# Two-chunk batching of the transpose, high/low split and state-reset path in the LIF kernel, with the matching PSUM, scratch-buffer and semaphore changes

A Trainium2 kernel in raw Bass, reviewed for correctness before it was run.

## The reference

~~~python
import numpy as np
import jax
import jax.numpy as jnp
def _softmax(x, axis=-1):
    return jax.nn.softmax(x, axis=axis)
def _gelu(x):
    return jax.nn.gelu(x, approximate=True)
def _silu(x):
    return jax.nn.silu(x)
def _sigmoid(x):
    return jax.nn.sigmoid(x)
def _layernorm(x, axis=-1, eps=1e-5):
    m = jnp.mean(x, axis=axis, keepdims=True)
    v = jnp.var(x, axis=axis, keepdims=True)
    return (x - m) / jnp.sqrt(v + eps)
def _scatter_add(tgt, idx, src, axis=0):
    return tgt.at[idx].add(src)
def _segment_sum(src, seg, n):
    return jax.ops.segment_sum(src, seg, n)
kernel_name = 'mk_conv_preact_d1_conv_nchw8_9882b9'
def setup_inputs(seed: int = 0):
    np.random.seed(seed)
    _w = jnp.asarray
    def _rec_inputs():
        import jax
        import jax.numpy as jnp
        _gk = jax.random.key(seed)
        x = -0.000125 + 0.9999 * jax.random.normal(jax.random.fold_in(_gk, 1), (32, 8, 256, 512), jnp.float32)
        return x
    x = _rec_inputs()
    def _L0_conv_setup():
        import jax, jax.numpy as jnp
        import numpy as np
        T, B, N, D = (32, 8, 256, 512)
        TAU = 2.0
        VTH = 1.0
        ALPHA = 4.0
        def _spike(v):
            s = jax.nn.sigmoid(ALPHA * v)
            return s + jax.lax.stop_gradient((v > 0).astype(v.dtype) - s)
        key = jax.random.key(seed)
        k0, k1, k2 = jax.random.split(key, 3)
        scale = 1.0 / np.sqrt(D)
        return {'x': jax.random.normal(k0, (T, B, N, D), jnp.float32), 'tr_mx': jnp.zeros((B, N, D), jnp.float32), 'W_lif': jax.random.normal(k1, (D, D), jnp.float32) * scale, 'b_lif': jnp.zeros((D,), jnp.float32), 'W_rec': jax.random.normal(k2, (D, D), jnp.float32) * scale, 'b_rec': jnp.zeros((D,), jnp.float32)}
    _L0_conv_all = _L0_conv_setup()
    _L0_conv_in = {k: v for k, v in _L0_conv_all.items() if k in ('tr_mx', 'W_lif', 'b_lif', 'W_rec', 'b_rec', )}
    del _L0_conv_all
    return {
        "x": x,
        "L0_conv_tr_mx": _L0_conv_in["tr_mx"],
        "L0_conv_W_lif": _L0_conv_in["W_lif"],
        "L0_conv_b_lif": _L0_conv_in["b_lif"],
        "L0_conv_W_rec": _L0_conv_in["W_rec"],
        "L0_conv_b_rec": _L0_conv_in["b_rec"],
    }
def reference(x, L0_conv_tr_mx, L0_conv_W_lif, L0_conv_b_lif, L0_conv_W_rec, L0_conv_b_rec):
    import jax
    import jax.numpy as jnp
    def _L0_conv_ref(x, tr_mx, W_lif, b_lif, W_rec, b_rec):
        import jax, jax.numpy as jnp
        import numpy as np
        T, B, N, D = (32, 8, 256, 512)
        TAU = 2.0
        VTH = 1.0
        ALPHA = 4.0
        def _spike(v):
            s = jax.nn.sigmoid(ALPHA * v)
            return s + jax.lax.stop_gradient((v > 0).astype(v.dtype) - s)
        inp = jnp.einsum('tbnd,de->tbne', x, W_lif) + b_lif
        def step(mem, i_t):
            mem = mem + (i_t - mem) / TAU
            sp = _spike(mem - VTH)
            mem = mem * (1.0 - sp)
            return (mem, sp)
        _, sp_seq = jax.lax.scan(step, tr_mx, inp)
        g = x * (1.0 - sp_seq)
        rec_x = jnp.einsum('tbnd,dp->tbnp', g, W_rec) + b_rec
        return rec_x
    def _gn(v, G=4, eps=1e-5):
        B_, C_, H_, W_ = v.shape
        g = v.reshape(B_, G, C_ // G, H_, W_)
        m = jnp.mean(g, axis=(2, 3, 4), keepdims=True)
        s = jnp.var(g, axis=(2, 3, 4), keepdims=True)
        return ((g - m) / jnp.sqrt(s + eps)).reshape(v.shape)
    def _ln_c(v, eps=1e-6):
        m = jnp.mean(v, axis=1, keepdims=True)
        s = jnp.var(v, axis=1, keepdims=True)
        return (v - m) / jnp.sqrt(s + eps)
    def _ln_t(v, eps=1e-5):
        m = jnp.mean(v, axis=-1, keepdims=True)
        s = jnp.var(v, axis=-1, keepdims=True)
        return (v - m) / jnp.sqrt(s + eps)
    def _to_tokens(v):
        B_, C_, H_, W_ = v.shape
        return v.reshape(B_, C_, H_ * W_).transpose(0, 2, 1)
    def _from_tokens(t, like):
        B_, C_, H_, W_ = like.shape
        return t.transpose(0, 2, 1).reshape(B_, C_, H_, W_)
    x = x + _L0_conv_ref(_gn(x), L0_conv_tr_mx, L0_conv_W_lif, L0_conv_b_lif, L0_conv_W_rec, L0_conv_b_rec)
    return x
_drawn_inputs = setup_inputs
def setup_inputs(seed=0):
    import zlib
    import numpy as np
    out = dict(_drawn_inputs(seed))
    spreads = {'L0_conv_tr_mx': (0.0, 0.587), 'L0_conv_b_lif': (0.0, 0.1), 'L0_conv_b_rec': (0.0, 0.1)}
    factors = {}
    for name, (base, spread) in spreads.items():
        noise = np.random.default_rng([zlib.crc32(name.encode()), seed]).standard_normal(out[name].shape)
        drawn = base * np.exp(spread * noise) if base else spread * noise
        out[name] = jnp.asarray(drawn.astype(out[name].dtype))
    for name, factor in factors.items():
        out[name] = (out[name] * factor).astype(out[name].dtype)
    return out
~~~

## The kernel before

This version passed the check below.

~~~python
from contextlib import ExitStack
import concourse.bass as bass
from concourse import mybir
P = 128
QUAD = 32
BANK = 512
def lif_block(nc: bass.Bass, x, tr_mx, w_lif, b_lif, w_rec, b_rec, out):
    f32 = mybir.dt.float32
    f32r = mybir.dt.float32r
    bf16 = mybir.dt.bfloat16
    ALU = mybir.AluOpType
    ACT = mybir.ActivationFunctionType
    T, B, N, D = x.shape
    GROUPS = 4
    R = B // GROUPS * N
    TPP = R // P
    C = D // P
    Q = P // QUAD
    M = R // QUAD
    S = T * GROUPS
    EPS = 1e-5
    SLOTS = 4
    AHEAD_BLK = 4
    AHEAD_NAT = 2
    BLK_INC = 16 * Q
    assert R == BANK and D == BANK and TPP == C == Q == GROUPS == SLOTS == 4
    x_rows = x.rearrange("t b n d -> (t b n) d")
    x_blk = x_rows.rearrange("(s m i) (q f) -> s q i m f", m=M, i=QUAD, q=Q)
    x_nat = x_rows.rearrange("(s j p) d -> s p j d", p=P, j=TPP)
    out_nat = out.rearrange("t b n d -> (t b n) d").rearrange("(s j p) d -> s p j d", p=P, j=TPP)
    mem_blk = tr_mx.rearrange("b n d -> (b n) d").rearrange("(g m i) (q f) -> g q i m f", m=M, i=QUAD, q=Q)
    w_lif_rows = w_lif.rearrange("(q c i) e -> q i c e", q=Q, i=QUAD)
    w_rec_rows = w_rec.rearrange("(q c i) e -> q i c e", q=Q, i=QUAD)
    b_lif_rows = b_lif.rearrange("(q c i) -> q i c", q=Q, i=QUAD)
    with ExitStack() as ctx:
        def sb(name, shape, dt=f32):
            return ctx.enter_context(nc.sbuf_tensor(name, shape, dt))
        def pb(name):
            return ctx.enter_context(nc.psum_tensor(name, [P, BANK], f32))
        def sem(name):
            return ctx.enter_context(nc.semaphore(name))
        blk_ring = [sb(f"blk_ring{i}", [P, M, P]) for i in range(SLOTS)]
        nat_ring = [sb(f"nat_ring{i}", [P, TPP, D]) for i in range(SLOTS)]
        unused = sb("unused", [P, M * P], bf16)
        xT = [sb(f"xT{i}", [P, 2, C, R], f32r) for i in range(2)]
        gated = [sb(f"gated{i}", [P, 2, C, R], f32r) for i in range(2)]
        state = [sb(f"state{g}", [P, C, R]) for g in range(GROUPS)]
        u_buf = [sb(f"u{i}", [P, R]) for i in range(2)]
        wl = sb("wl", [P, 2, C, D], f32r)
        wr = sb("wr", [P, 2, C, D], f32r)
        b_rec_bc = sb("b_rec_bc", [P, D])
        b_lif_col = sb("b_lif_col", [P, C])
        averaging = sb("averaging", [P, P])
        minus_half = sb("minus_half", [P, 2])
        sums = sb("sums", [P, 2])
        squares = sb("squares", [P, 2])
        neg_mean = sb("neg_mean", [P, 2])
        var_eps = sb("var_eps", [P, 2])
        rstd = sb("rstd", [P, 2])
        shift = sb("shift", [P, 2])
        raw_w_lif, raw_w_rec = state[3], state[2]
        TB = 3
        xT_ps = [pb(f"xT_ps{i}") for i in range(TB)]
        y_ps = [pb(f"y_ps{i}") for i in range(2)]
        r_ps = [pb(f"r_ps{i}") for i in range(2)]
        stat_ps = pb("stat_ps")
        blk_loaded = [sem(f"blk_loaded{i}") for i in range(SLOTS)]
        nat_loaded = [sem(f"nat_loaded{i}") for i in range(SLOTS)]
        out_stored = [sem(f"out_stored{i}") for i in range(SLOTS)]
        w_lif_loaded = sem("w_lif_loaded")
        w_rec_loaded = sem("w_rec_loaded")
        b_lif_loaded = sem("b_lif_loaded")
        b_rec_loaded = sem("b_rec_loaded")
        mem_loaded = [sem(f"mem_loaded{g}") for g in range(GROUPS)]
        averaging_ready = sem("averaging_ready")
        half_ready = sem("half_ready")
        wl_hi_ready = sem("wl_hi_ready")
        wl_ready = sem("wl_ready")
        wr_hi_ready = sem("wr_hi_ready")
        wr_ready = sem("wr_ready")
        mem_transposed = sem("mem_transposed")
        sum_ready = sem("sum_ready")
        mean_ready = sem("mean_ready")
        neg_mean_ready = sem("neg_mean_ready")
        var_ready = sem("var_ready")
        var_eps_ready = sem("var_eps_ready")
        rstd_ready = sem("rstd_ready")
        shift_ready = sem("shift_ready")
        squares_ready = sem("squares_ready")
        xn_ready = sem("xn_ready")
        chunk_transposed = sem("chunk_transposed")
        hi_ready = sem("hi_ready")
        lo_ready = sem("lo_ready")
        y_ready = sem("y_ready")
        u_ready = sem("u_ready")
        gated_ready = sem("gated_ready")
        reset_done = sem("reset_done")
        state_ready = sem("state_ready")
        residual_ready = sem("residual_ready")
        r_ready = sem("r_ready")
        out_ready = sem("out_ready")
        block = ctx.enter_context(nc.Block())
        LOOP_FIRST = 4
        LOOPS = (S - AHEAD_BLK - LOOP_FIRST) // SLOTS
        LOOP_END = LOOPS * SLOTS
        LAST_Q = S - LOOP_END
        def has(b, q, d):
            return not isinstance(b, int) or 0 <= b + q + d < S
        def starts_pair(b, q):
            return q % 2 == 0 and has(b, q, 2)
        def means_after(b, q):
            return 0 if has(b, q, -1) else 2
        def variances_after(b, q):
            return 2 if has(b, q, -1) else 3
        def dma_count(b, q, inc=16):
            return b * (inc // SLOTS) + inc * (q // SLOTS + 1)
        @block.sync
        def _(sp):
            def load_blk(b, q):
                for h in range(Q):
                    sp.dma_start(blk_ring[q % SLOTS][h * QUAD:(h + 1) * QUAD],
                                 x_blk[b + q, h]).then_inc(blk_loaded[q % SLOTS], 16)
            def load_nat(b, q):
                sp.dma_start(nat_ring[q % SLOTS][:], x_nat[b + q]).then_inc(nat_loaded[q % SLOTS], 16)
            def replace_blk(b, q):
                sp.wait_ge(chunk_transposed, (b + q - AHEAD_BLK) * C + C)
                load_blk(b, q)
            def first_nat(q):
                sp.wait_ge(mem_transposed, (q + 1) * C)
                load_nat(0, q)
            def store(b, q):
                sp.wait_ge(out_ready, (b + q + 1) * TPP)
                sp.dma_start(out_nat[b + q], nat_ring[q % SLOTS][:]).then_inc(out_stored[q % SLOTS], 16)
            def step(b, q):
                if has(b, q, AHEAD_BLK):
                    replace_blk(b, q + AHEAD_BLK)
                if has(b, q, AHEAD_NAT):
                    sp.wait_ge(out_stored[(q + AHEAD_NAT) % SLOTS], dma_count(b, q + AHEAD_NAT - SLOTS))
                    load_nat(b, q + AHEAD_NAT)
                store(b, q - 1)
            load_blk(0, 0)
            for h in range(Q):
                sp.dma_start(raw_w_lif[h * QUAD:(h + 1) * QUAD], w_lif_rows[h]).then_inc(w_lif_loaded, 16)
            load_blk(0, 1)
            for h in range(Q):
                sp.dma_start(b_lif_col[h * QUAD:(h + 1) * QUAD], b_lif_rows[h],
                             allow_slow_non_contiguous=True).then_inc(b_lif_loaded, 16)
            for g in range(GROUPS):
                for h in range(Q):
                    sp.dma_start(nat_ring[g][h * QUAD:(h + 1) * QUAD].rearrange("p j d -> p (j d)").rearrange("p (m f) -> p m f", m=M),
                                 mem_blk[g, h]).then_inc(mem_loaded[g], 16)
                if g == 0:
                    sp.dma_start(b_rec_bc[:], b_rec.partition_broadcast(P)).then_inc(b_rec_loaded, 16)
                    for h in range(Q):
                        sp.dma_start(raw_w_rec[h * QUAD:(h + 1) * QUAD], w_rec_rows[h]).then_inc(w_rec_loaded, 16)
                    load_blk(0, 2)
                    load_blk(0, 3)
            first_nat(0)
            first_nat(1)
            replace_blk(0, 4)
            replace_blk(0, 5)
            first_nat(2)
            store(0, 0)
            step(0, 2)
            first_nat(3)
            step(0, 3)
            with sp.Fori(0, LOOPS) as i:
                for q in range(LOOP_FIRST, LOOP_FIRST + SLOTS):
                    step(i * SLOTS, q)
            for q in range(LOOP_FIRST, LAST_Q + 1):
                step(LOOP_END, q)
            for i in range(SLOTS):
                sp.wait_ge(out_stored[i], 16 * (S // SLOTS))
        @block.gpsimd
        def _(pool):
            nc.gpsimd.memset(averaging[:], 1.0 / (R * D)).then_inc(averaging_ready, 1)
            nc.gpsimd.memset(minus_half[:], -0.5).then_inc(half_ready, 1)
            pool.wait_ge(half_ready, 1)
            def scales(b, q, n=2):
                cols = slice(q % 2, q % 2 + n)
                pool.wait_ge(var_eps_ready, b + q + n)
                nc.gpsimd.tensor_tensor(rstd[:, cols], var_eps[:, cols], minus_half[:, cols], ALU.pow).then_inc(rstd_ready, n)
                pool.wait_ge(rstd_ready, b + q + n)
                nc.gpsimd.tensor_tensor(shift[:, cols], neg_mean[:, cols], rstd[:, cols], ALU.mult).then_inc(shift_ready, n)
            def add_bias(b, q, j):
                if j == 0:
                    pool.wait_ge(nat_loaded[q % SLOTS], dma_count(b, q))
                rows = nat_ring[q % SLOTS][:, j, :]
                nc.gpsimd.tensor_tensor(rows, rows, b_rec_bc[:], ALU.add).then_inc(residual_ready, 1)
            def step(b, q):
                if starts_pair(b, q):
                    scales(b, q + 2)
                if has(b, q, 1):
                    for j in range(TPP):
                        add_bias(b, q + 1, j)
            for q in range(2):
                scales(0, q, 1)
            for k in range(C):
                pool.wait_ge(wr_hi_ready, k + 1)
                nc.gpsimd.tensor_tensor(wr[:, 1, k, :], raw_w_rec[:, k, :], wr[:, 0, k, :].bitcast(f32),
                                        ALU.subtract).then_inc(wr_ready, 1)
            pool.wait_ge(b_rec_loaded, 16)
            for j in range(TPP):
                add_bias(0, 0, j)
            for q in range(LOOP_FIRST):
                step(0, q)
            with pool.Fori(0, LOOPS) as i:
                for q in range(LOOP_FIRST, LOOP_FIRST + SLOTS):
                    step(i * SLOTS, q)
            for q in range(LOOP_FIRST, LAST_Q + 1):
                step(LOOP_END, q)
        @block.scalar
        def _(act):
            def hi_part(b, q, c):
                act.wait_ge(chunk_transposed, (b + q) * C + c + 1)
                nc.scalar.activation(xT[q % 2][:, 0, c, :], xT_ps[c % TB][:], ACT.Copy).then_inc(hi_ready, 1)
            def total(b, q, n=2):
                act.wait_ge(blk_loaded[q % SLOTS], dma_count(b, q, BLK_INC))
                if has(b, q, -1):
                    act.wait_ge(sum_ready if q % 2 and n == 2 else squares_ready, b + q)
                nc.scalar.activation(unused[:], blk_ring[q % SLOTS][:].rearrange("p m f -> p (m f)"), ACT.Copy,
                                     accum_out=sums[:, q % 2:q % 2 + 1]).then_inc(sum_ready, 1)
            def negate_means(b, q, n=2):
                cols = slice(q % 2, q % 2 + n)
                act.wait_ge(mean_ready, b + q + n)
                nc.scalar.activation(neg_mean[:, cols], stat_ps[:, cols], ACT.Copy, scale=-1.0).then_inc(neg_mean_ready, n)
            def deviations(b, q, n=2):
                if n == 1 or q % 2 == 0:
                    act.wait_ge(neg_mean_ready, b + q + n)
                else:
                    act.wait_ge(squares_ready, b + q)
                nc.scalar.activation(unused[:], blk_ring[q % SLOTS][:].rearrange("p m f -> p (m f)"), ACT.Square,
                                     bias=neg_mean[:, q % 2:q % 2 + 1],
                                     accum_out=squares[:, q % 2:q % 2 + 1]).then_inc(squares_ready, 1)
            def normalise(b, q, n=2):
                act.wait_ge(shift_ready, b + q + 1 if n == 1 else b + q - q % 2 + 2)
                slot = blk_ring[q % SLOTS]
                nc.scalar.activation(slot[:], slot[:], ACT.Identity, bias=shift[:, q % 2:q % 2 + 1],
                                     scale=rstd[:, q % 2:q % 2 + 1]).then_inc(xn_ready, 1)
            def halve(b, q, e):
                act.wait_ge(reset_done, (b + q) * C + e + 1)
                st = state[q % GROUPS][:, e, :]
                nc.scalar.activation(st, st, ACT.Identity, bias=b_lif_col[:, e:e + 1], scale=0.5).then_inc(state_ready, 1)
            def first_state(g):
                for e in range(C):
                    act.wait_ge(mem_transposed, g * C + e + 1)
                    st = state[g][:, e, :]
                    nc.scalar.activation(st, st, ACT.Identity, bias=b_lif_col[:, e:e + 1]).then_inc(state_ready, 1)
            def halves(b, q):
                for e in range(C):
                    halve(b, q, e)
            def step(b, q, after_first_states=True):
                if starts_pair(b, q):
                    total(b, q + 2)
                    total(b, q + 3)
                    negate_means(b, q + 2)
                    deviations(b, q + 2)
                    deviations(b, q + 3)
                if has(b, q, 1):
                    if has(b, q, -1):
                        act.wait_ge(gated_ready, (b + q) * C)
                    for c in range(C):
                        hi_part(b, q + 1, c)
                if after_first_states:
                    halves(b, q - 1)
                else:
                    first_state(q + 1)
                if has(b, q, 2):
                    normalise(b, q + 2)
            total(0, 0, 1)
            negate_means(0, 0, 1)
            deviations(0, 0, 1)
            normalise(0, 0, 1)
            total(0, 1, 1)
            negate_means(0, 1, 1)
            deviations(0, 1, 1)
            for c in range(C):
                hi_part(0, 0, c)
            normalise(0, 1, 1)
            act.wait_ge(b_lif_loaded, 16 * Q)
            first_state(0)
            for q in range(GROUPS - 1):
                step(0, q, after_first_states=False)
            for q in range(GROUPS - 2):
                halves(0, q)
            step(0, GROUPS - 1)
            with act.Fori(0, LOOPS) as i:
                for q in range(LOOP_FIRST, LOOP_FIRST + SLOTS):
                    step(i * SLOTS, q)
            for q in range(LOOP_FIRST, LAST_Q + 1):
                step(LOOP_END, q)
        @block.vector
        def _(dve):
            def split_w_lif(chunks):
                dve.wait_ge(w_lif_loaded, 16 * Q)
                for k in chunks:
                    raw = raw_w_lif[:, k, :].rearrange("p (q c i) -> p q c i", q=Q, i=QUAD)
                    hi, lo = (wl[:, part, k, :].rearrange("p (c q i) -> p q c i", q=Q, i=QUAD) for part in range(2))
                    nc.vector.tensor_copy(hi, raw).then_inc(wl_hi_ready, 1)
                    dve.wait_ge(wl_hi_ready, k + 1)
                    nc.vector.tensor_tensor(lo, raw, hi.bitcast(f32), ALU.subtract).then_inc(wl_ready, 1)
            def transpose_chunk(b, q, c):
                if c == 0:
                    dve.wait_ge(xn_ready, b + q + 1)
                if c == TB:
                    dve.wait_ge(lo_ready, (b + q) * C + 1)
                elif c == 0 and has(b, q, -1):
                    dve.wait_ge(lo_ready, (b + q) * C)
                nc.vector.transpose(xT_ps[c % TB][:], blk_ring[q % SLOTS][:, :, c * QUAD:(c + 1) * QUAD]
                                    ).then_inc(chunk_transposed, 1)
            def transpose_mem(g):
                dve.wait_ge(mem_loaded[g], 16 * Q)
                if g == 2:
                    dve.wait_ge(wr_ready, C)
                if g == 3:
                    dve.wait_ge(wl_ready, C)
                blocked = nat_ring[g][:].rearrange("p j d -> p (j d)").rearrange("p (m f) -> p m f", m=M)
                for c in range(C):
                    nc.vector.transpose(state[g][:, c, :], blocked[:, :, c * QUAD:(c + 1) * QUAD]).then_inc(mem_transposed, 1)
            def lo_part(b, q, c):
                dve.wait_ge(hi_ready, (b + q) * C + c + 1)
                nc.vector.tensor_tensor(xT[q % 2][:, 1, c, :], xT_ps[c % TB][:], xT[q % 2][:, 0, c, :].bitcast(f32),
                                        ALU.subtract).then_inc(lo_ready, 1)
            def spike(b, q, e):
                n = (b + q) * C + e + 1
                u, st = u_buf[e % 2], state[q % GROUPS][:, e, :]
                dve.wait_ge(y_ready, n)
                dve.wait_ge(state_ready, n)
                nc.vector.tensor_tensor(u[:], y_ps[e % 2][:], st, ALU.add).then_inc(u_ready, 1)
                dve.wait_ge(u_ready, n)
                nc.vector.scalar_tensor_tensor(gated[q % 2][:, :, e, :], u[:].unsqueeze(1).broadcast_to([P, 2, R]), 2.0,
                                               xT[q % 2][:, :, e, :].bitcast(f32), ALU.is_le, ALU.mult).then_inc(gated_ready, 1)
                nc.vector.scalar_tensor_tensor(st, u[:], 2.0, u[:], ALU.is_le, ALU.mult).then_inc(reset_done, 1)
            def output(b, q, j):
                dve.wait_ge(r_ready, (b + q) * TPP + j + 1)
                dve.wait_ge(residual_ready, (b + q) * TPP + j + 1)
                rows = nat_ring[q % SLOTS][:, j, :]
                nc.vector.tensor_tensor(rows, r_ps[j % 2][:], rows, ALU.add).then_inc(out_ready, 1)
            def add_eps(b, q, n=2):
                dve.wait_ge(var_ready, b + q + n)
                nc.vector.tensor_scalar(var_eps[:, q % 2:q % 2 + n], stat_ps[:, 2 + q % 2:2 + q % 2 + n], EPS, None,
                                        ALU.add).then_inc(var_eps_ready, n)
            def step(b, q):
                for part in range(4):
                    if has(b, q, 0):
                        spike(b, q, part)
                    if has(b, q, 1) and part == 1:
                        transpose_chunk(b, q + 1, 0)
                        transpose_chunk(b, q + 1, 1)
                        transpose_chunk(b, q + 1, 2)
                    if has(b, q, -1):
                        output(b, q - 1, part)
                    if has(b, q, 1) and part == 1:
                        lo_part(b, q + 1, 0)
                        transpose_chunk(b, q + 1, 3)
                        lo_part(b, q + 1, 1)
                    if has(b, q, 1) and part == 2:
                        lo_part(b, q + 1, 2)
                        lo_part(b, q + 1, 3)
                    if starts_pair(b, q) and part == variances_after(b, q):
                        add_eps(b, q + 2)
                    if isinstance(b, int) and b + q + 1 < GROUPS and part == 0:
                        transpose_mem(q + 1)
            split_w_lif(range(0, 2))
            add_eps(0, 0, 1)
            split_w_lif(range(2, C))
            for c in range(TB):
                transpose_chunk(0, 0, c)
            add_eps(0, 1, 1)
            for c in range(C):
                lo_part(0, 0, c)
                if c == 0:
                    transpose_chunk(0, 0, TB)
            transpose_mem(0)
            dve.wait_ge(w_rec_loaded, 16 * Q)
            for k in range(C):
                nc.vector.tensor_copy(wr[:, 0, k, :], raw_w_rec[:, k, :]).then_inc(wr_hi_ready, 1)
            for q in range(LOOP_FIRST):
                step(0, q)
            with dve.Fori(0, LOOPS) as i:
                for q in range(LOOP_FIRST, LOOP_FIRST + SLOTS):
                    step(i * SLOTS, q)
            for q in range(LOOP_FIRST, LAST_Q + 1):
                step(LOOP_END, q)
        @block.tensor
        def _(pe):
            def means(b, q, n=2):
                pe.wait_ge(sum_ready, b + q + n)
                if has(b, q, -1):
                    pe.wait_ge(var_eps_ready, b + q)
                cols = slice(q % 2, q % 2 + n)
                nc.tensor.matmul(stat_ps[:, cols], averaging[:], sums[:, cols], start=True, stop=True).then_inc(mean_ready, n)
            def variances(b, q, n=2):
                pe.wait_ge(squares_ready, b + q + n)
                nc.tensor.matmul(stat_ps[:, 2 + q % 2:2 + q % 2 + n], averaging[:], squares[:, q % 2:q % 2 + n],
                                 start=True, stop=True).then_inc(var_ready, n)
            def lif_product(b, q, e):
                if has(b, q, -1) or e >= 2:
                    pe.wait_ge(u_ready, (b + q) * C + e - 1)
                hi, lo = xT[q % 2][:, 0], xT[q % 2][:, 1]
                cols = slice(e * P, (e + 1) * P)
                for k in range(C):
                    if e == 0:
                        pe.wait_ge(lo_ready, (b + q) * C + k + 1)
                    nc.tensor.matmul(y_ps[e % 2][:], wl[:, 1, k, cols], hi[:, k, :], start=k == 0, stop=False)
                    nc.tensor.matmul(y_ps[e % 2][:], wl[:, 0, k, cols], lo[:, k, :], start=False, stop=False)
                    last = nc.tensor.matmul(y_ps[e % 2][:], wl[:, 0, k, cols], hi[:, k, :], start=False, stop=k == C - 1)
                last.then_inc(y_ready, 1)
            def rec_product(b, q, j):
                if j == 0:
                    pe.wait_ge(gated_ready, (b + q) * C + C)
                if has(b, q, -1) or j >= 2:
                    pe.wait_ge(out_ready, (b + q) * TPP + j - 1)
                hi, lo = gated[q % 2][:, 0], gated[q % 2][:, 1]
                cols = slice(j * P, (j + 1) * P)
                for k in range(C):
                    nc.tensor.matmul(r_ps[j % 2][:], lo[:, k, cols], wr[:, 0, k, :], start=k == 0, stop=False)
                    nc.tensor.matmul(r_ps[j % 2][:], hi[:, k, cols], wr[:, 1, k, :], start=False, stop=False)
                    last = nc.tensor.matmul(r_ps[j % 2][:], hi[:, k, cols], wr[:, 0, k, :], start=False, stop=k == C - 1)
                last.then_inc(r_ready, 1)
            def step(b, q):
                for part in range(4):
                    if has(b, q, 0):
                        lif_product(b, q, part)
                    if has(b, q, -1):
                        rec_product(b, q - 1, part)
                    if starts_pair(b, q) and part == means_after(b, q):
                        means(b, q + 2)
                    if starts_pair(b, q) and part == variances_after(b, q):
                        variances(b, q + 2)
            pe.wait_ge(averaging_ready, 1)
            for q in range(2):
                means(0, q, 1)
                variances(0, q, 1)
            pe.wait_ge(wl_ready, C)
            step(0, 0)
            pe.wait_ge(wr_ready, C)
            for q in range(1, LOOP_FIRST):
                step(0, q)
            with pe.Fori(0, LOOPS) as i:
                for q in range(LOOP_FIRST, LOOP_FIRST + SLOTS):
                    step(i * SLOTS, q)
            for q in range(LOOP_FIRST, LAST_Q + 1):
                step(LOOP_END, q)
_INS = ["x", "L0_conv_tr_mx", "L0_conv_W_lif", "L0_conv_b_lif", "L0_conv_W_rec", "L0_conv_b_rec"]
def kernel(**inputs):
    import numpy as _np
    import concourse.bacc as _bacc
    from concourse import mybir as _mybir
    from concourse.bass_utils import run_bass_kernel_spmd as _run
    nc = _bacc.Bacc("TRN2", target_bir_lowering=False, num_devices=1)
    arrays, args = {}, []
    for name in _INS:
        a = _np.ascontiguousarray(inputs[name])
        arrays[f"in_{name}_dram"] = a
        args.append(nc.dram_tensor(f"in_{name}_dram", a.shape, _mybir.dt.from_np(a.dtype), kind="ExternalInput").ap())
    out_shape = arrays["in_x_dram"].shape
    args.append(nc.dram_tensor("out_0_dram", out_shape, _mybir.dt.float32, kind="ExternalOutput").ap())
    lif_block(nc, *args)
    r = _run(nc, [arrays], core_ids=[0])
    return r.results[0]["out_0_dram"]
~~~

## The change

The change halves the number of transpose, high/low split and state-reset instructions on the Vector and Scalar engines by handling two 128-column chunks per instruction. A single VectorE transpose fills a two-bank PSUM tensor, and one ScalarE copy and one VectorE subtract split it into high and low parts. The state reset runs once per pair of LIF chunks over a joint `u` buffer. Semaphores advance by 2 per batched instruction, and a wait on `reset_done` protects the shared `u` buffer from being overwritten too early.

~~~diff
--- before.py
+++ after.py
@@ -34,19 +34,19 @@
     b_lif_rows = b_lif.rearrange("(q c i) -> q i c", q=Q, i=QUAD)
     with ExitStack() as ctx:
         def sb(name, shape, dt=f32):
             return ctx.enter_context(nc.sbuf_tensor(name, shape, dt))
-        def pb(name):
-            return ctx.enter_context(nc.psum_tensor(name, [P, BANK], f32))
+        def pb(name, shape=(P, BANK)):
+            return ctx.enter_context(nc.psum_tensor(name, list(shape), f32))
         def sem(name):
             return ctx.enter_context(nc.semaphore(name))
         blk_ring = [sb(f"blk_ring{i}", [P, M, P]) for i in range(SLOTS)]
         nat_ring = [sb(f"nat_ring{i}", [P, TPP, D]) for i in range(SLOTS)]
         unused = sb("unused", [P, M * P], bf16)
         xT = [sb(f"xT{i}", [P, 2, C, R], f32r) for i in range(2)]
         gated = [sb(f"gated{i}", [P, 2, C, R], f32r) for i in range(2)]
         state = [sb(f"state{g}", [P, C, R]) for g in range(GROUPS)]
-        u_buf = [sb(f"u{i}", [P, R]) for i in range(2)]
+        u_buf = sb("u", [P, 2, R])
         wl = sb("wl", [P, 2, C, D], f32r)
         wr = sb("wr", [P, 2, C, D], f32r)
         b_rec_bc = sb("b_rec_bc", [P, D])
         b_lif_col = sb("b_lif_col", [P, C])
@@ -58,10 +58,9 @@
         var_eps = sb("var_eps", [P, 2])
         rstd = sb("rstd", [P, 2])
         shift = sb("shift", [P, 2])
         raw_w_lif, raw_w_rec = state[3], state[2]
-        TB = 3
-        xT_ps = [pb(f"xT_ps{i}") for i in range(TB)]
+        xT_ps = pb("xT_ps", (P, 2, BANK))
         y_ps = [pb(f"y_ps{i}") for i in range(2)]
         r_ps = [pb(f"r_ps{i}") for i in range(2)]
         stat_ps = pb("stat_ps")
         blk_loaded = [sem(f"blk_loaded{i}") for i in range(SLOTS)]
@@ -211,10 +210,10 @@
                 step(LOOP_END, q)
         @block.scalar
         def _(act):
             def hi_part(b, q, c):
-                act.wait_ge(chunk_transposed, (b + q) * C + c + 1)
-                nc.scalar.activation(xT[q % 2][:, 0, c, :], xT_ps[c % TB][:], ACT.Copy).then_inc(hi_ready, 1)
+                act.wait_ge(chunk_transposed, (b + q) * C + c + 2)
+                nc.scalar.activation(xT[q % 2][:, 0, c:c + 2, :], xT_ps[:], ACT.Copy).then_inc(hi_ready, 2)
             def total(b, q, n=2):
                 act.wait_ge(blk_loaded[q % SLOTS], dma_count(b, q, BLK_INC))
                 if has(b, q, -1):
                     act.wait_ge(sum_ready if q % 2 and n == 2 else squares_ready, b + q)
@@ -258,10 +257,10 @@
                     deviations(b, q + 3)
                 if has(b, q, 1):
                     if has(b, q, -1):
                         act.wait_ge(gated_ready, (b + q) * C)
-                    for c in range(C):
-                        hi_part(b, q + 1, c)
+                    hi_part(b, q + 1, 0)
+                    hi_part(b, q + 1, 2)
                 if after_first_states:
                     halves(b, q - 1)
                 else:
                     first_state(q + 1)
@@ -273,10 +272,10 @@
             normalise(0, 0, 1)
             total(0, 1, 1)
             negate_means(0, 1, 1)
             deviations(0, 1, 1)
-            for c in range(C):
-                hi_part(0, 0, c)
+            hi_part(0, 0, 0)
+            hi_part(0, 0, 2)
             normalise(0, 1, 1)
             act.wait_ge(b_lif_loaded, 16 * Q)
             first_state(0)
             for q in range(GROUPS - 1):
@@ -298,17 +297,15 @@
                     hi, lo = (wl[:, part, k, :].rearrange("p (c q i) -> p q c i", q=Q, i=QUAD) for part in range(2))
                     nc.vector.tensor_copy(hi, raw).then_inc(wl_hi_ready, 1)
                     dve.wait_ge(wl_hi_ready, k + 1)
                     nc.vector.tensor_tensor(lo, raw, hi.bitcast(f32), ALU.subtract).then_inc(wl_ready, 1)
-            def transpose_chunk(b, q, c):
+            def transpose_chunks(b, q, c):
                 if c == 0:
                     dve.wait_ge(xn_ready, b + q + 1)
-                if c == TB:
-                    dve.wait_ge(lo_ready, (b + q) * C + 1)
-                elif c == 0 and has(b, q, -1):
-                    dve.wait_ge(lo_ready, (b + q) * C)
-                nc.vector.transpose(xT_ps[c % TB][:], blk_ring[q % SLOTS][:, :, c * QUAD:(c + 1) * QUAD]
-                                    ).then_inc(chunk_transposed, 1)
+                if has(b, q, -1) or c:
+                    dve.wait_ge(lo_ready, (b + q) * C + c)
+                chunks = blk_ring[q % SLOTS][:, :, c * QUAD:(c + 2) * QUAD].rearrange("p m (c i) -> p c m i", c=2)
+                nc.vector.transpose(xT_ps[:].rearrange("p c (m i) -> p c m i", i=QUAD), chunks).then_inc(chunk_transposed, 2)
             def transpose_mem(g):
                 dve.wait_ge(mem_loaded[g], 16 * Q)
                 if g == 2:
                     dve.wait_ge(wr_ready, C)
@@ -317,21 +314,25 @@
                 blocked = nat_ring[g][:].rearrange("p j d -> p (j d)").rearrange("p (m f) -> p m f", m=M)
                 for c in range(C):
                     nc.vector.transpose(state[g][:, c, :], blocked[:, :, c * QUAD:(c + 1) * QUAD]).then_inc(mem_transposed, 1)
             def lo_part(b, q, c):
-                dve.wait_ge(hi_ready, (b + q) * C + c + 1)
-                nc.vector.tensor_tensor(xT[q % 2][:, 1, c, :], xT_ps[c % TB][:], xT[q % 2][:, 0, c, :].bitcast(f32),
-                                        ALU.subtract).then_inc(lo_ready, 1)
+                dve.wait_ge(hi_ready, (b + q) * C + c + 2)
+                nc.vector.tensor_tensor(xT[q % 2][:, 1, c:c + 2, :], xT_ps[:], xT[q % 2][:, 0, c:c + 2, :].bitcast(f32),
+                                        ALU.subtract).then_inc(lo_ready, 2)
             def spike(b, q, e):
                 n = (b + q) * C + e + 1
-                u, st = u_buf[e % 2], state[q % GROUPS][:, e, :]
+                u, st = u_buf[:, e % 2, :], state[q % GROUPS]
                 dve.wait_ge(y_ready, n)
                 dve.wait_ge(state_ready, n)
-                nc.vector.tensor_tensor(u[:], y_ps[e % 2][:], st, ALU.add).then_inc(u_ready, 1)
+                if e % 2 == 0 and (has(b, q, -1) or e):
+                    dve.wait_ge(reset_done, n - 1)
+                nc.vector.tensor_tensor(u, y_ps[e % 2][:], st[:, e, :], ALU.add).then_inc(u_ready, 1)
                 dve.wait_ge(u_ready, n)
-                nc.vector.scalar_tensor_tensor(gated[q % 2][:, :, e, :], u[:].unsqueeze(1).broadcast_to([P, 2, R]), 2.0,
+                nc.vector.scalar_tensor_tensor(gated[q % 2][:, :, e, :], u.unsqueeze(1).broadcast_to([P, 2, R]), 2.0,
                                                xT[q % 2][:, :, e, :].bitcast(f32), ALU.is_le, ALU.mult).then_inc(gated_ready, 1)
-                nc.vector.scalar_tensor_tensor(st, u[:], 2.0, u[:], ALU.is_le, ALU.mult).then_inc(reset_done, 1)
+                if e % 2:
+                    nc.vector.scalar_tensor_tensor(st[:, e - 1:e + 1, :], u_buf[:], 2.0, u_buf[:],
+                                                   ALU.is_le, ALU.mult).then_inc(reset_done, 2)
             def output(b, q, j):
                 dve.wait_ge(r_ready, (b + q) * TPP + j + 1)
                 dve.wait_ge(residual_ready, (b + q) * TPP + j + 1)
                 rows = nat_ring[q % SLOTS][:, j, :]
@@ -344,34 +345,28 @@
                 for part in range(4):
                     if has(b, q, 0):
                         spike(b, q, part)
                     if has(b, q, 1) and part == 1:
-                        transpose_chunk(b, q + 1, 0)
-                        transpose_chunk(b, q + 1, 1)
-                        transpose_chunk(b, q + 1, 2)
+                        transpose_chunks(b, q + 1, 0)
                     if has(b, q, -1):
                         output(b, q - 1, part)
                     if has(b, q, 1) and part == 1:
                         lo_part(b, q + 1, 0)
-                        transpose_chunk(b, q + 1, 3)
-                        lo_part(b, q + 1, 1)
+                        transpose_chunks(b, q + 1, 2)
                     if has(b, q, 1) and part == 2:
                         lo_part(b, q + 1, 2)
-                        lo_part(b, q + 1, 3)
                     if starts_pair(b, q) and part == variances_after(b, q):
                         add_eps(b, q + 2)
                     if isinstance(b, int) and b + q + 1 < GROUPS and part == 0:
                         transpose_mem(q + 1)
             split_w_lif(range(0, 2))
             add_eps(0, 0, 1)
             split_w_lif(range(2, C))
-            for c in range(TB):
-                transpose_chunk(0, 0, c)
+            transpose_chunks(0, 0, 0)
             add_eps(0, 1, 1)
-            for c in range(C):
-                lo_part(0, 0, c)
-                if c == 0:
-                    transpose_chunk(0, 0, TB)
+            lo_part(0, 0, 0)
+            transpose_chunks(0, 0, 2)
+            lo_part(0, 0, 2)
             transpose_mem(0)
             dve.wait_ge(w_rec_loaded, 16 * Q)
             for k in range(C):
                 nc.vector.tensor_copy(wr[:, 0, k, :], raw_w_rec[:, k, :]).then_inc(wr_hi_ready, 1)
@@ -399,10 +394,10 @@
                     pe.wait_ge(u_ready, (b + q) * C + e - 1)
                 hi, lo = xT[q % 2][:, 0], xT[q % 2][:, 1]
                 cols = slice(e * P, (e + 1) * P)
                 for k in range(C):
-                    if e == 0:
-                        pe.wait_ge(lo_ready, (b + q) * C + k + 1)
+                    if e == 0 and k % 2 == 0:
+                        pe.wait_ge(lo_ready, (b + q) * C + k + 2)
                     nc.tensor.matmul(y_ps[e % 2][:], wl[:, 1, k, cols], hi[:, k, :], start=k == 0, stop=False)
                     nc.tensor.matmul(y_ps[e % 2][:], wl[:, 0, k, cols], lo[:, k, :], start=False, stop=False)
                     last = nc.tensor.matmul(y_ps[e % 2][:], wl[:, 0, k, cols], hi[:, k, :], start=False, stop=k == C - 1)
                 last.then_inc(y_ready, 1)
~~~

## The check

The check is the build for the chip, then a run in the instruction-level simulator with its race detector on. The run must end, and the outputs must be finite and agree with the reference within bounds. The ways it can end:

A. it passes
B. a data race: two accesses to the same memory (SBUF, PSUM or DRAM) that nothing orders, a PSUM bank conflict among them
C. a semaphore race: a wait that different increments can meet, or an increment or clear that is not ordered with a wait and can change what the wait sees
D. deadlock or hang: instructions wait on each other for ever, whether the build finds the cycle, the simulator stops, or the run times out
E. NaN or inf turns up in an output or on the way
F. wrong values: finite, but they differ from the reference by more than the check allows
G. a read of memory that was never written or still holds another tile's data, or an access out of bounds
H. the build refuses the kernel: no space, an operand or instruction that the hardware rules do not allow, or a check of the builder such as low-precision accumulation
I. the chip stops the program with an error

## The review, before the run

**PSUM `xT_ps`, single-buffered over two banks.**
- VectorE writes it in `transpose_chunks`, ScalarE reads it in `hi_part`, and VectorE reads it in `lo_part`.
- `hi_part` waits `chunk_transposed >= (b+q)*C + c + 2`, which is 2 or 4 within a sample. Each transpose adds 2.
- `lo_part` waits `hi_ready >= ... + c + 2`, so the two engines never read these banks together.
- The next transpose waits `lo_ready >= (b + q) * C + c`. For c=2 that is the first `lo_part`. For c=0 it is everything from the previous sample.
- Only sample 0 with c=0 skips that wait, and nothing has used the banks by then.
- Banks in use are 2 (`xT_ps`) + 2 (`y_ps`) + 2 (`r_ps`) + 1 (`stat_ps`) = 7 of 8. No other tensor shares these two.

**Joint `u` buffer.**
- At odd e the reset reads both halves after `wait_ge(u_ready, n)`, so both writes have landed.
- At even e the next write to half 0 waits `reset_done >= n - 1`. For e=2 of sample s that is 4s+2, supplied by the reset at e=1. For e=0 it is 4s, supplied by the previous sample's e=3.
- Half 1 is written one part later, behind the same wait. The earlier `gated` reads precede that reset in VectorE's queue.
- The first trip skips the wait correctly through `has(b, q, -1) or e`.

**State.**
- The reset writes `st[:, e - 1:e + 1, :]`. Both columns were read by `u` instructions already known complete, and `state_ready >= n` covers the earlier ScalarE writes.
- `halve` waits for 4s+e+1. The counter moves 0, 2, 4, so odd thresholds are met only after the pair is written.

**`xT` reuse.** `hi_part` for sample s+1 still follows `gated_ready >= s*C`. That implies sample s-1's LIF products and gating are finished. `lo_part` inherits this through `hi_ready`. TensorE waits for `lo_ready` at k=0 (+2) and k=2 (+4), covering both chunks each time.

**Input ring.** SP waits for `chunk_transposed` at a full multiple of 4. That value needs both transposes of the sample, so no slot is reloaded early.

**Deadlock.**
- The VectorE order is T(0), output 1, lo(0), T(2), spike 2, output 2, lo(2). ScalarE runs hi(0) then hi(2), which interleaves without a cycle.
- Step 0 is the tightest place. VectorE waits in `lo_part(0, 1, 0)` for ScalarE, which waits for the means of samples 2 and 3.
- TensorE issues those means after `lif_product(0,0,2)`. That product needs only `u_ready >= 1`, already given by `spike(0,0,0)`. The chain closes.
- In the prologue, `add_eps(0, 1, 1)` depends on `deviations(0,1,1)`, which ScalarE issues before its first `hi_part`.
- The loop covers 30 trips of four samples. The tail runs to step 128, where the spike and transpose guards are false.

**Layout.** The source view is `p m (c i) -> p c m i` and the destination is `p c (m i) -> p c m i`. Flattened, both walk (c, m, i), so each 32×32 block lands at chunk c, row block m. This matches the old single-chunk result. High, low and reset operands are all [128, 2, 512].

**Numerics and initialisation.** Every element sees the same operations in the same order as before, so spike decisions do not move. Both `u` halves are written before the first reset. No use of `TB` remains.

**Least trusted place.**
- This is the transpose with three free dimensions and a 1024-element fp32 output over two banks.
- `split_w_lif` already gives VectorE three non-mergeable free dimensions, and the old transpose took a strided multi-dimensional source.
- The Trainium skill's SBUF page ("An operand's partitions come from dim 0 alone") records VectorE and ScalarE PSUM accesses stepping a 2 KiB row into the next bank of the same partition. One instruction may therefore span banks, and the 512-column bank limit binds matmul outputs only.
- What remains is an undocumented builder limit on the transpose operand.

Chances: A 0.87, B 0.04, C 0.01, D 0.02, E 0.005, F 0.02, G 0.005, H 0.025, I 0.005.

Forecast: A.

## The result

The version passed the check.

## Why

The version keeps every exchange in order at the larger grain of two chunks per instruction. The one run of this version shown is a pass. No run with a part left out is shown, so the failures described below are reasoned from the code and are not run.

**The shared transpose banks.** `xT_ps` went from three one-bank tensors to one two-bank tensor, so one transpose fills all of it.
- ScalarE reads it behind `act.wait_ge(chunk_transposed, (b + q) * C + c + 2)`.
- VectorE's subtract follows behind `dve.wait_ge(hi_ready, (b + q) * C + c + 2)`.
- The next transpose waits `dve.wait_ge(lo_ready, (b + q) * C + c)`. Since the subtract follows the copy, that one wait covers both readers.

The program order had to change with the buffer. The old code could issue three transposes before the first `lo_part`. The new code places `transpose_chunks(b, q + 1, 2)` after `lo_part(b, q + 1, 0)`. If the second transpose came first, with its wait kept, VectorE would wait for an increment that only a later instruction in its own queue supplies, which is a hang. If the wait were dropped as well, chunks 0 and 1 could be overwritten before they were read.

**The joint `u` buffer.** The reset now comes only at odd `e` and reads both halves. It follows `dve.wait_ge(u_ready, n)`, so both halves have been written. The previous code reset after every chunk, and the `u_ready` wait of the chunk in between stood between a reset and the next write of its half. With one reset per pair, no `u_ready` wait comes after the reset and before the write of half 0. The new line `dve.wait_ge(reset_done, n - 1)` takes that role.
- For `e` = 2 the threshold is 4s+2, supplied by the reset at `e` = 1.
- For `e` = 0 it is 4s, supplied by the last reset of the sample before.

At `e` = 0 the other waits of `spike` do not imply the reset: `lif_product` for chunk 0 asks only for `u_ready` up to chunk 2 of the previous sample. Whether the race detector would report that same-engine reuse without the new wait is not run.

**Counts.** Each batched instruction adds 2, so a sample still adds 4 to `chunk_transposed`, `hi_ready`, `lo_ready` and `reset_done`. Unchanged waiters, such as `replace_blk` and `halve`, therefore keep their thresholds. Increments of 2 on a compute semaphore were already in the version that passed, for example `.then_inc(mean_ready, n)`. An increment left at 1 on the reset would give `reset_done` = 1 where `spike` for `e` = 2 of sample 0 waits for 2, and VectorE would stop there.

**Step 0.** In code order ScalarE runs `negate_means(0, 2)` before `hi_part(0, 1, 0)`, and VectorE's `lo_part(0, 1, 0)` needs that `hi_part`. TensorE issues those means after `lif_product(0, 0, 2)`, which needs `u_ready` of 1. `spike(0, 0, 0)` has already given it, so no cycle forms.

**Layout.** Source `p m (c i) -> p c m i` and destination `p c (m i) -> p c m i` both run chunk, row block, column. Swapping c and m on one side would pair blocks of different chunks, which would give wrong values if the builder accepted the differing shapes.

The pass also settles that the builder accepts the two-bank fp32 transpose with three free dimensions. It does not settle which of the waits are strictly needed, nor whether the change is faster.

## On a chip

The Trainium skill's SBUF page reports VectorE and ScalarE PSUM copies on trn2 that step into the next bank, but it leaves other instructions unmeasured, so the VectorE transpose that writes two banks has no chip evidence shown. No chip run of this version is shown either, so its results and timing on silicon are open.

## The review in hindsight

The forecast was right. Two steps decided it. The first was to trace the new wait with numbers: "For e=2 of sample s that is 4s+2, supplied by the reset at e=1. For e=0 it is 4s, supplied by the previous sample's e=3." The second was to walk the single-buffered `xT_ps` through transpose, copy and subtract in VectorE's real order and find no wait on a later instruction of the same queue.

The closing of step 0 through `lif_product(0,0,2)` and `u_ready >= 1` was also sound, at the place the review named as the tightest.

The doubt it left open, a builder limit on the transpose operand, could not be closed from the code alone: `split_w_lif` shows three free dimensions only for a copy and a subtract. The pass closed it.

One small gap remains. The review lists "Each transpose adds 2" without saying why an increment of 2 is allowed on a compute semaphore. The unchanged `.then_inc(mean_ready, n)` in the passing version would have closed that in a line.

## What to carry to other kernels

When several one-chunk buffers become one shared buffer, check the issue order of the engine that both refills and drains it as well as the wait: a refill that waits for a drain placed later in the same queue cannot start. When a per-chunk instruction is merged into one per pair, list which later writes were ordered only by waits that sat between the old instructions, and look for the new wait that replaces them. Keep the total increments per sample unchanged where possible, and in either case recount every waiter, including the DMA reloads that the change does not touch: a threshold inside a pair is now met only when the whole pair is done.
